# A change to a kernel

A Trainium2 kernel in Tile. Each change is traced through the code before it is run; then its result is given, and at the end why.

## The inputs

From the reference program:

~~~python
kernel_name = 'mk_conv_seq_d2_conv_nhwc64_547b87'
~~~

The reference program's inputs, by name, type and shape:

~~~text
x: float32 [8, 32, 32, 64]
L0_conv_W_curv: float32 [64, 64]
L0_conv_b_curv: float32 [64]
L0_conv_fn_gamma: float32 [64]
L0_conv_fn_beta: float32 [64]
L0_conv_W_det: float32 [64, 64]
L0_conv_b_det: float32 [64]
L0_conv_dw1: float32 [3, 3, 1, 64]
L0_conv_dw2: float32 [3, 3, 1, 64]
L0_conv_bn_gamma: float32 [64]
L0_conv_bn_beta: float32 [64]
L0_conv_W_coeff: float32 [128, 4]
L0_conv_b_coeff: float32 [4]
L0_conv_generators: float32 [4, 64, 64]
L0_conv_W_geo: float32 [384, 64]
L0_conv_b_geo: float32 [64]
L0_conv_W_hol: float32 [3, 64]
L0_conv_b_hol: float32 [64]
L0_conv_W_gate: float32 [64, 64]
L0_conv_b_gate: float32 [64]
L0_conv_layer_scale: float32 [64]
L1_conv_W_curv: float32 [64, 64]
L1_conv_b_curv: float32 [64]
L1_conv_fn_gamma: float32 [64]
L1_conv_fn_beta: float32 [64]
L1_conv_W_det: float32 [64, 64]
L1_conv_b_det: float32 [64]
L1_conv_dw1: float32 [3, 3, 1, 64]
L1_conv_dw2: float32 [3, 3, 1, 64]
L1_conv_bn_gamma: float32 [64]
L1_conv_bn_beta: float32 [64]
L1_conv_W_coeff: float32 [128, 4]
L1_conv_b_coeff: float32 [4]
L1_conv_generators: float32 [4, 64, 64]
L1_conv_W_geo: float32 [384, 64]
L1_conv_b_geo: float32 [64]
L1_conv_W_hol: float32 [3, 64]
L1_conv_b_hol: float32 [64]
L1_conv_W_gate: float32 [64, 64]
L1_conv_b_gate: float32 [64]
L1_conv_layer_scale: float32 [64]
~~~

## The kernel

This version passes the check below. Lines that stand in the diff are not repeated here, as marked.

~~~python
from contextlib import ExitStack
import concourse.bass as bass
import concourse.tile as tile
from concourse import mybir
from concourse._compat import with_exitstack
F32 = mybir.dt.float32
AF = mybir.ActivationFunctionType
ALU = mybir.AluOpType
B, HH, WW, D = 8, 32, 32, 64
S = HH * WW
NB = B // 2
CH = 512
G = 4
SHIFTS = (1, 2, 4)
EPS = 1e-6
P = 128
NW = 341
O1, O2, O3, O4 = 1, 5, 21, 85
VW = NW + 16
MT = ((0, 128), (128, 128), (256, 85))
M_GEO, M_GEOR, M_GN, M_GT, M_END = 6, 12, 15, 19, 23
NRAW = M_END * 64 + 8
B_CURV, B_DET, B_R, B_GATE, B_GEO, B_G, B_END = 0, 1, 2, 5, 6, 10, 14
(V_BCURV, V_GAMMA, V_BETA, V_BDET, V_BR, V_BNG, V_BNB, V_BGEO, V_BHOL, V_BGATE, V_LS, V_WH0) = (
    0, 1, 2, 3, 4, 7, 8, 9, 10, 11, 12, 13)
V_DW1, V_DW2, V_END = 14, 23, 32
C_ID, C_CEN, C_SEL, C_MV, C_MC, C_IDH, C_END = 0, 128, 256, 768, 770, 772, 804
K_MV, K_MC, K_IDH, K_END = 256, 258, 260, 292
# ... lines 29 to 34 stand in the diff
    dram = ctx.enter_context(tc.tile_pool(name="dram", bufs=2, space=bass.MemoryType.DRAM))
    ps = ctx.enter_context(tc.tile_pool(name="ps", bufs=5, space=bass.MemoryType.PSUM))
    acc = ctx.enter_context(tc.tile_pool(name="acc", bufs=3, space=bass.MemoryType.PSUM))
    counter = [0]
    def name(s):
        counter[0] += 1
        return f"{s}_{counter[0]}"
    def bank(s="ps"):
        return ps.tile([P, CH], F32, tag="ps", name=name(s))
    def small(s):
        return work.tile([P, CH], F32, tag="small", name=name(s), bufs=12)
# ... lines 46 to 73 stand in the diff
        return t[:, 1 + c * 16 : 17 + c * 16, 1 : WW + 1]
    def img(ap):
        return ap.rearrange("p (r w) -> p r w", w=WW)
    xr = x.rearrange("(h c p n) d -> c p h n d", h=2, c=2 * NB, p=P)
    outr = out.rearrange("(h c p n) d -> c p h (n d)", h=2, c=2 * NB, p=P)
# ... lines 79 to 99 stand in the diff
        L = Layer()
        rawt = wide(f"raw{li}")
        raw = rawt.rearrange("p g n -> p (g n)")[:, 0:NRAW]
# ... lines 103 to 123 stand in the diff
        kr = small("kr")[:, 0:192].rearrange("p (s d) -> p s d", s=3)
        tt(kk, geo[:, 1], m[:, M_GEOR : M_GEOR + 3], ALU.subtract)
# ... lines 126 to 175 stand in the diff
        for a0 in (0, 2):
            p2 = bank()
# ... lines 178 to 202 stand in the diff
                pws = [bank(), bank()]
                for i in range(half):
                    for rt in range(2):
# ... lines 206 to 212 stand in the diff
                                start=True,
                                stop=True,
                            )
                nw = n * half
                for rt in range(2):
                    evacuate(
                        W[:, :, dst + rt * nw : dst + (rt + 1) * nw],
                        pws[rt][:, 0 : nw * 8].rearrange("p (w j) -> p j w", j=8),
                    )
            letters = [bd[:, B_G + a] for a in range(G)]
            product(O2, letters, gw)
            product(O3, letters, w2)
            yield
            for ab in range(0, 16, 8):
                lefts = [w2[:, (i % 4) * 4 + i // 4, :] for i in range(ab, ab + 8)]
                product(O4 + 16 * ab, lefts, w2)
# ... lines 229 to 235 stand in the diff
                        start=(quarter == 0 and j == 0),
                        stop=(quarter == 3 and j == 7),
                    )
            yield
        for mi, mj in ((0, 1), (0, 2), (1, 2)):
# ... lines 241 to 256 stand in the diff
            )
# ... lines 258 to 270 stand in the diff
            xk = cols(q, c)
# ... lines 272 to 313 stand in the diff
        xn = [rows(XN, c) for c in range(2)]
        pd = [bank(), bank()]
        halves([(pd[c], L.bd[:, B_DET], xn[c], c, True, True) for c in range(2)])
# ... lines 317 to 393 stand in the diff
            )
        return u
    def apply(L, us, flips, more=()):
        pa = [bank(), bank()]
        for g in range(G):
            halves([(pa[c], L.bd[:, B_G + g], us[c][:, g], flips[c], g == 0, g == G - 1 and not more)
                    for c in range(2)])
        for i, pair in enumerate(more):
            halves([(pa[c], ident_on_halves, pair[c][0], pair[c][1], False, i == len(more) - 1) for c in range(2)])
        return pa
# ... lines 404 to 415 stand in the diff
            ct[:, 0:10, bs].unsqueeze(3).to_broadcast([P, 10, 4, 4]),
            ct[:, 1:11, bs].unsqueeze(2).to_broadcast([P, 10, 4, 4]),
            ALU.mult,
# ... lines 419 to 425 stand in the diff
        t2 = small("t2v")[:, 0:128].rearrange("p (j a b) -> p j a b", j=8, a=4)
        tt(
            t2,
            a1.unsqueeze(3).to_broadcast([P, 8, 4, 4]),
            b1.unsqueeze(2).to_broadcast([P, 8, 4, 4]),
            ALU.mult,
        )
        v2 = v[:, 0:8, O2:O3]
        tt(v2, a2, b2, ALU.add)
        tt(v2, v2, t2.rearrange("p j a b -> p j (a b)"), ALU.add)
        v3 = v[:, 0:8, O3:O4]
        tt(
            v3.rearrange("p j (a b) -> p j a b", a=4),
            a1.unsqueeze(3).to_broadcast([P, 8, 4, 16]),
            b2.unsqueeze(2).to_broadcast([P, 8, 4, 16]),
            ALU.mult,
        )
        t3 = small("t3v")
        tt(
            t3.rearrange("p (j a b) -> p j a b", j=8, b=4),
            a2.unsqueeze(3).to_broadcast([P, 8, 16, 4]),
            b1.unsqueeze(2).to_broadcast([P, 8, 16, 4]),
            ALU.mult,
        )
        tt(v3, v3, t3.rearrange("p (j c) -> p j c", j=8), ALU.add)
        tt(
            v[:, 0:8, O4:NW].rearrange("p j (a b) -> p j a b", a=16),
            a2.unsqueeze(3).to_broadcast([P, 8, 16, 16]),
            b2.unsqueeze(2).to_broadcast([P, 8, 16, 16]),
            ALU.mult,
# ... lines 456 to 482 stand in the diff
        for h in range(2):
# ... lines 484 to 570 stand in the diff
    for q in range(1, NB):
        load_chunk(q, 0)
        load_chunk(q, 1)
# ... lines 574 to 587 stand in the diff
    half = np.kron(np.eye(2), np.ones((64, 64)))
    c[:, C_CEN : C_CEN + 128] = np.eye(128) - half / 64
    for q in range(4):
        for h in range(2):
            for g in range(4):
                c[32 * q + 4 * h + g, C_SEL + g * 128 + h * 64 : C_SEL + g * 128 + (h + 1) * 64] = 1.0
    for h in range(2):
        c[h * 64 : (h + 1) * 64, C_MV + h] = 1.0 / 64
        c[h * 64 : (h + 1) * 64, C_MC + h] = 0.01 / 64
        for j in range(32):
            c[h * 64 + h * 32 + j, C_IDH + j] = 1.0
    return c
def _layer(np, inputs, li):
    w = {k[len(f"L{li}_conv_") :]: np.asarray(v) for k, v in inputs.items() if k.startswith(f"L{li}_conv_")}
    geo = w["W_geo"].reshape(6, 64, 64)
    mats = [w["W_curv"], w["W_det"]] + [np.roll(w["W_det"], s, axis=1) for s in SHIFTS] + [w["W_gate"]]
    mats += list(geo) + [np.roll(geo[2 * i + 1], s, axis=0) for i, s in enumerate(SHIFTS)]
    mats += list(w["generators"]) + [g.T for g in w["generators"]]
    mats += [w["W_coeff"][:64], w["W_coeff"][64:]]
    pack = np.concatenate(mats, axis=1)
    vecs = [w["b_curv"], w["fn_gamma"], w["fn_beta"], w["b_det"]] + [np.roll(w["b_det"], s) for s in SHIFTS]
    vecs += [w[n] for n in ("bn_gamma", "bn_beta", "b_geo", "b_hol", "b_gate", "layer_scale")] + [w["W_hol"][0]]
    vec = np.concatenate(
        [np.stack(vecs, axis=1), w["dw1"].reshape(9, 64).T, w["dw2"].reshape(9, 64).T], axis=1
    )
    bco = np.zeros((P, 1), np.float32)
    for q in range(4):
        for h in range(2):
            bco[32 * q + 4 * h : 32 * q + 4 * h + 4, 0] = w["b_coeff"]
    return {"pack": pack, "vec": vec, "whol": w["W_hol"].reshape(192), "bco": bco}
def kernel(**inputs):
    import numpy as _np
    import concourse.bacc as _bacc
    import concourse.tile as _tile
    from concourse import mybir as _mybir
    from concourse.bass_utils import run_bass_kernel_spmd as _run
    nc = _bacc.Bacc("TRN2", target_bir_lowering=False, num_devices=1)
    arrays = {}
    def given(name, a):
        a = _np.ascontiguousarray(a)
        arrays[name] = a
        return nc.dram_tensor(name, a.shape, _mybir.dt.from_np(a.dtype), kind="ExternalInput").ap()
    x = given("in_x", _np.asarray(inputs["x"]).reshape(B * S, D))
    consts = given("in_const", _constants(_np))
    layers = [_layer(_np, inputs, li) for li in range(2)]
    args = [[given(f"in_{n}{li}", w[n]) for li, w in enumerate(layers)] for n in ("pack", "vec", "whol", "bco")]
    out = nc.dram_tensor("out_0", (B * S, D), _mybir.dt.float32, kind="ExternalOutput").ap()
    with _tile.TileContext(nc) as tc:
        conv_seq_kernel(tc, x, consts, *args, out)
    r = _run(nc, [arrays], core_ids=[0])
    return _np.asarray(r.results[0]["out_0"]).reshape(B, HH, WW, D)
~~~

## The check

Each version is built for the chip and then run in the instruction-level simulator with its race detector on. The run must end, and the outputs must be finite and agree with the reference within bounds. A version can fail by a data race, a semaphore race, a deadlock, NaN or inf, wrong values, a read of memory that it has not written, or a refusal by the build. The simulator fills memory that was never written with NaN and refuses most reads of bytes that still belong to an earlier tile. Tile gives a tile its slot at its first write; tiles of one tag take their slots in the order in which the code first writes them, while other ready work may be reordered; a deadlock over slots is found when the kernel is built.

## Change 1, to the kernel above

~~~diff
--- before.py
+++ after.py
@@ -29,6 +29,14 @@
 @with_exitstack
 def conv_seq_kernel(ctx: ExitStack, tc: tile.TileContext, x, consts, packs, vecs, whols, bcoefs, out):
     nc = tc.nc
+    class InOrder:
+        def __init__(self, engine):
+            self.engine = engine
+        def __getattr__(self, op):
+            def issue(*args, **kwargs):
+                return tc.keep_in_program_order(getattr(self.engine, op)(*args, **kwargs))
+            return issue
+    pe, dve, act, pool, sp = (InOrder(e) for e in (nc.tensor, nc.vector, nc.scalar, nc.gpsimd, nc.sync))
     keep = ctx.enter_context(tc.tile_pool(name="keep", bufs=1))
     lay = ctx.enter_context(tc.tile_pool(name="lay", bufs=2))
     work = ctx.enter_context(tc.tile_pool(name="work", bufs=2))
@@ -46,28 +54,28 @@
     def wide(s):
         return work.tile([P, G, CH], F32, tag="wide", name=name(s), bufs=4)
     cst = keep.tile([P, K_END], F32, tag="cst", name="cst")
-    nc.sync.dma_start(cst[:, 0:256], consts[:, 0:256])
-    nc.scalar.dma_start(cst[:, 256:K_END], consts[:, C_MV:C_END])
+    sp.dma_start(cst[:, 0:256], consts[:, 0:256])
+    act.dma_start(cst[:, 256:K_END], consts[:, C_MV:C_END])
     ident = cst[:, C_ID : C_ID + 128]
     center = cst[:, C_CEN : C_CEN + 128]
     eps_t = keep.tile([P, 1], F32, tag="eps", name="eps_t")
-    nc.vector.memset(eps_t, EPS)
+    dve.memset(eps_t, EPS)
     mv = keep.tile([P, 2, 32], F32, tag="mv", name="mv")
-    nc.vector.memset(mv, 0.0)
+    dve.memset(mv, 0.0)
     sel = keep.tile([P, 4, 128], F32, tag="sel", name="sel")
-    nc.vector.memset(sel, 0.0)
+    dve.memset(sel, 0.0)
     for i in range(4):
-        nc.scalar.dma_start(sel[32 * i : 32 * i + 32, i, :], consts[32 * i : 32 * i + 32, C_SEL : C_SEL + 128])
+        act.dma_start(sel[32 * i : 32 * i + 32, i, :], consts[32 * i : 32 * i + 32, C_SEL : C_SEL + 128])
     for i in range(2):
-        nc.vector.tensor_copy(mv[:, i, 0:8:4], cst[:, K_MV + 2 * i : K_MV + 2 * i + 2])
+        dve.tensor_copy(mv[:, i, 0:8:4], cst[:, K_MV + 2 * i : K_MV + 2 * i + 2])
     X = keep.tile([P, NB * S], F32, tag="X", name="X")
     XNs = [keep.tile([P, HH + 2, WW + 2], F32, tag=f"XN{i}", name=f"XN{i}") for i in range(2)]
     Y1s = [keep.tile([P, HH + 2, WW + 2], F32, tag=f"Y{i}", name=f"Y{i}") for i in range(2)]
     for t in XNs + Y1s:
-        nc.gpsimd.memset(t[:, 0, :], 0.0)
-        nc.gpsimd.memset(t[:, HH + 1, :], 0.0)
-        nc.gpsimd.memset(t[:, 1 : HH + 1, 0], 0.0)
-        nc.gpsimd.memset(t[:, 1 : HH + 1, WW + 1], 0.0)
+        pool.memset(t[:, 0, :], 0.0)
+        pool.memset(t[:, HH + 1, :], 0.0)
+        pool.memset(t[:, 1 : HH + 1, 0], 0.0)
+        pool.memset(t[:, 1 : HH + 1, WW + 1], 0.0)
     def cols(q, c):
         return X[:, q * S + c * CH : q * S + (c + 1) * CH]
     def rows(t, c):
@@ -79,21 +87,21 @@
     def load_chunk(q, c):
         xin = work.tile([P, 4, 2, 64], F32, tag="small", name=name("xin"), bufs=12)
         for h in range(2):
-            (nc.sync, nc.scalar)[h].dma_start(xin[:, :, h, :], xr[2 * q + c, :, h])
+            (sp, act)[h].dma_start(xin[:, :, h, :], xr[2 * q + c, :, h])
         pt = bank()
         for n in range(4):
-            nc.tensor.transpose(pt[:, n * 128 : (n + 1) * 128], xin[:, n].rearrange("p h d -> p (h d)"), ident)
-        nc.vector.tensor_copy(
+            pe.transpose(pt[:, n * 128 : (n + 1) * 128], xin[:, n].rearrange("p h d -> p (h d)"), ident)
+        dve.tensor_copy(
             cols(q, c).rearrange("p (t n) -> p n t", n=4), pt.rearrange("p (n t) -> p n t", n=4)
         )
     def store_chunk(q, c):
         pt = bank()
         xv = cols(q, c).rearrange("p (t n) -> p n t", n=4)
         for n in range(4):
-            nc.tensor.transpose(pt[:, n * 128 : (n + 1) * 128], xv[:, n, :], ident)
+            pe.transpose(pt[:, n * 128 : (n + 1) * 128], xv[:, n, :], ident)
         yo = work.tile([P, 2, 256], F32, tag="small", name=name("yo"), bufs=12)
-        nc.scalar.copy(yo.rearrange("p h (n d) -> p h n d", n=4), pt.rearrange("p (n h d) -> p h n d", n=4, h=2))
-        nc.sync.dma_start(outr[2 * q + c], yo)
+        act.copy(yo.rearrange("p h (n d) -> p h n d", n=4), pt.rearrange("p (n h d) -> p h n d", n=4, h=2))
+        sp.dma_start(outr[2 * q + c], yo)
     class Layer:
         pass
     def prepare(li):
@@ -103,21 +111,21 @@
         vec = lay.tile([P, V_END], F32, tag="vec", name=f"vec{li}")
         rolled = small(f"rolled{li}")[:, 0:384].rearrange("p (s t d) -> p s t d", s=3, t=2)
         for h in range(2):
-            nc.sync.dma_start(raw[h * 64 : (h + 1) * 64, :], packs[li])
-            nc.scalar.dma_start(vec[h * 64 : (h + 1) * 64, :], vecs[li])
+            sp.dma_start(raw[h * 64 : (h + 1) * 64, :], packs[li])
+            act.dma_start(vec[h * 64 : (h + 1) * 64, :], vecs[li])
             for i, s in enumerate(SHIFTS):
                 g = packs[li][:, (M_GEO + 2 * i) * 64 : (M_GEO + 2 * i + 2) * 64].rearrange("p (t d) -> p t d", t=2)
-                nc.scalar.dma_start(rolled[h * 64 : h * 64 + 64 - s, i], g[s:64])
-                nc.scalar.dma_start(rolled[h * 64 + 64 - s : (h + 1) * 64, i], g[0:s])
+                act.dma_start(rolled[h * 64 : h * 64 + 64 - s, i], g[s:64])
+                act.dma_start(rolled[h * 64 + 64 - s : (h + 1) * 64, i], g[0:s])
         wh = lay.tile([P, 192], F32, tag="wh", name=f"wh{li}")
-        nc.scalar.dma_start(wh, whols[li].partition_broadcast(P))
+        act.dma_start(wh, whols[li].partition_broadcast(P))
         bco = lay.tile([8, 1], F32, tag="bco", name=f"bco{li}")
-        nc.scalar.dma_start(bco, bcoefs[li][0:8])
+        act.dma_start(bco, bcoefs[li][0:8])
         m = raw[:, 0 : M_END * 64].rearrange("p (m d) -> p m d", d=64)
         bd = lay.tile([P, B_END, 64], F32, tag="bd", name=f"bd{li}")
-        tt = nc.vector.tensor_tensor
-        nc.scalar.copy(bd[:, B_CURV : B_DET + 1], m[:, 0:2])
-        nc.scalar.copy(bd[:, B_GATE], m[:, 5])
+        tt = dve.tensor_tensor
+        act.copy(bd[:, B_CURV : B_DET + 1], m[:, 0:2])
+        act.copy(bd[:, B_GATE], m[:, 5])
         tt(bd[:, B_R : B_R + 3], m[:, 2:5], m[:, 1:2].to_broadcast([P, 3, 64]), ALU.add)
         geo = m[:, M_GEO : M_GEO + 6].rearrange("p (s t) d -> p t s d", t=2)
         kk = small("kk")[:, 0:192].rearrange("p (s d) -> p s d", s=3)
@@ -126,50 +134,46 @@
         tt(kk, kk, geo[:, 0], ALU.add)
         tt(kr, rolled[:, :, 1], geo[:, 1], ALU.subtract)
         tt(kr, kr, rolled[:, :, 0], ALU.add)
-        nc.vector.tensor_scalar_mul(bd[:, B_GEO : B_GEO + 3], kk, 0.5)
+        dve.tensor_scalar_mul(bd[:, B_GEO : B_GEO + 3], kk, 0.5)
         tt(kr, kr, kk, ALU.add)
         tt(kr[:, 0], kr[:, 0], kr[:, 1], ALU.add)
         tt(kr[:, 0], kr[:, 0], kr[:, 2], ALU.add)
-        nc.vector.tensor_scalar_mul(bd[:, B_GEO + 3], kr[:, 0], -0.5)
+        dve.tensor_scalar_mul(bd[:, B_GEO + 3], kr[:, 0], -0.5)
         ga = small("ga")[:, 0:256].rearrange("p (g d) -> p g d", g=G)
         tt(ga, m[:, M_GT : M_GT + G], m[:, M_GN : M_GN + G], ALU.subtract)
-        nc.vector.tensor_scalar_mul(bd[:, B_G : B_G + G], ga, 0.1)
+        dve.tensor_scalar_mul(bd[:, B_G : B_G + G], ga, 0.1)
         gw = lay.tile([P, G, 64], F32, tag="gw", name=f"gw{li}")
-        nc.vector.tensor_scalar_mul(gw, ga, -0.1)
+        dve.tensor_scalar_mul(gw, ga, -0.1)
         co = lay.tile([P, 3, 8], F32, tag="co", name=f"co{li}")
-        nc.vector.memset(co, 0.0)
+        dve.memset(co, 0.0)
         for h in range(2):
             r = slice(h * 64, (h + 1) * 64)
             for f in range(2):
                 o = 4 * (h ^ f)
-                nc.scalar.copy(co[r, f, o : o + 4], raw[r, M_END * 64 : M_END * 64 + 4])
-            nc.vector.tensor_scalar_mul(
+                act.copy(co[r, f, o : o + 4], raw[r, M_END * 64 : M_END * 64 + 4])
+            dve.tensor_scalar_mul(
                 co[r, 2, 4 * h : 4 * h + 4], raw[r, M_END * 64 + 4 : M_END * 64 + 8], 0.1
             )
         br = lay.tile([P, 3], F32, tag="br", name=f"br{li}")
         tt(br, vec[:, V_BR : V_BR + 3], vec[:, V_BDET : V_BDET + 1].to_broadcast([P, 3]), ALU.add)
         dw2 = lay.tile([P, 9], F32, tag="dw2", name=f"dw2_{li}")
-        nc.vector.tensor_scalar_mul(dw2, vec[:, V_DW2 : V_DW2 + 9], vec[:, V_BNG : V_BNG + 1])
+        dve.tensor_scalar_mul(dw2, vec[:, V_DW2 : V_DW2 + 9], vec[:, V_BNG : V_BNG + 1])
         hbc = lay.tile([P, 1], F32, tag="hbc", name=f"hbc{li}")
         tt(hbc, vec[:, V_BHOL : V_BHOL + 1], vec[:, V_BGEO : V_BGEO + 1], ALU.add)
         tt(hbc, hbc, vec[:, V_WH0 : V_WH0 + 1], ALU.add)
-        nc.vector.tensor_scalar_mul(wh, wh, 1.0 / (S * D))
+        dve.tensor_scalar_mul(wh, wh, 1.0 / (S * D))
         wh4 = lay.tile([P, 64], F32, tag="wh4", name=f"wh4_{li}")
-        nc.vector.tensor_scalar_mul(wh4, wh[:, 64:128], 0.5)
+        dve.tensor_scalar_mul(wh4, wh[:, 64:128], 0.5)
         L.vec, L.wh, L.wh4, L.bco, L.bd, L.co, L.gw, L.dw2, L.hbc, L.br = vec, wh, wh4, bco, bd, co, gw, dw2, hbc, br
         return L
     def v1(L, i):
         return L.vec[:, i : i + 1]
     def halves(specs):
-        first = True
         for h in range(2):
             for o, wt, mov, flip, start, stop in specs:
                 r = slice(h * 64, (h + 1) * 64)
                 t = (h ^ flip) * 64
-                ins = nc.tensor.matmul(o[t : t + 64], wt[r], mov[r], start=start, stop=stop)
-                if not first:
-                    tc.keep_in_program_order(ins)
-                first = False
+                pe.matmul(o[t : t + 64], wt[r], mov[r], start=start, stop=stop)
     def words(L):
         gw, bd = L.gw, L.bd
         w2 = wide("w2").rearrange("p g n -> p (g n)")[:, 0:1024].rearrange("p (w d) -> p w d", d=64)
@@ -178,25 +182,25 @@
             for a in (a0, a0 + 1):
                 halves([(p2[:, (a - a0) * 256 : (a - a0 + 1) * 256], bd[:, B_G + a], gw.rearrange("p g d -> p (g d)"),
                          0, True, True)])
-            nc.vector.tensor_copy(w2[:, a0 * 4 : a0 * 4 + 8, :].rearrange("p w d -> p (w d)"), p2)
+            dve.tensor_copy(w2[:, a0 * 4 : a0 * 4 + 8, :].rearrange("p w d -> p (w d)"), p2)
             yield
         pq = [acc.tile([P, CH], F32, tag="acc", name=name("pq")) for _ in MT]
         evacuated = [0]
         def evacuate(dst, src):
             evacuated[0] += 1
             if evacuated[0] % 2:
-                nc.scalar.copy(dst, src)
+                act.copy(dst, src)
             else:
-                nc.vector.tensor_copy(dst, src)
+                dve.tensor_copy(dst, src)
         for quarter in range(4):
             W = work.tile([P, 8, NW], F32, tag="v", name=name("W"))
             def js(jh):
                 j0 = jh * 32 + quarter * 8
                 return slice(j0, j0 + 8)
-            nc.gpsimd.tensor_copy(W[:, :, 0], cst[:, K_IDH + quarter * 8 : K_IDH + quarter * 8 + 8])
+            pool.tensor_copy(W[:, :, 0], cst[:, K_IDH + quarter * 8 : K_IDH + quarter * 8 + 8])
             for jh in range(2):
                 r = slice(jh * 64, (jh + 1) * 64)
-                nc.gpsimd.tensor_copy(W[r, :, O1:O2], gw[r, :, js(jh)].rearrange("p g j -> p j g"))
+                pool.tensor_copy(W[r, :, O1:O2], gw[r, :, js(jh)].rearrange("p g j -> p j g"))
             def product(dst, lefts, right):
                 n = right.shape[1]
                 half = len(lefts) // 2
@@ -206,7 +210,7 @@
                         left = lefts[rt * half + i]
                         r = slice(rt * 64, (rt + 1) * 64)
                         for jh in range(2):
-                            nc.tensor.matmul(
+                            pe.matmul(
                                 pws[rt][jh * 64 : (jh + 1) * 64, i * n * 8 : (i + 1) * n * 8],
                                 left[r],
                                 right[r, :, js(jh)],
@@ -229,7 +233,7 @@
                 yield
             for mi, (m0, mn) in enumerate(MT):
                 for j in range(8):
-                    nc.tensor.matmul(
+                    pe.matmul(
                         pq[mi][0:mn, m0:NW],
                         W[:, j, m0 : m0 + mn],
                         W[:, j, m0:NW],
@@ -241,16 +245,16 @@
             (m0, mn), (n0, nn) = MT[mi], MT[mj]
             t = small("mirror")
             evacuate(t[0:mn, 0:nn], pq[mi][0:mn, n0 : n0 + nn])
-            nc.tensor.transpose(pq[mj][0:nn, m0 : m0 + mn], t[0:mn, 0:nn], ident[0:mn, 0:mn])
+            pe.transpose(pq[mj][0:nn, m0 : m0 + mn], t[0:mn, 0:nn], ident[0:mn, 0:mn])
         T8 = lay.tile([P, 3, NW], F32, tag="T8", name=name("T8"))
         for mi, (m0, mn) in enumerate(MT):
             q, t = pq[mi][0:mn], T8[0:mn, mi]
-            nc.vector.tensor_copy(t[:, 0:1], q[:, 0:1])
-            nc.vector.tensor_scalar_mul(t[:, O1:O2], q[:, O1:O2], -1.0)
-            nc.vector.tensor_copy(
+            dve.tensor_copy(t[:, 0:1], q[:, 0:1])
+            dve.tensor_scalar_mul(t[:, O1:O2], q[:, O1:O2], -1.0)
+            dve.tensor_copy(
                 t[:, O2:O3].rearrange("p (a b) -> p a b", a=4), q[:, O2:O3].rearrange("p (b a) -> p a b", a=4)
             )
-            nc.vector.tensor_scalar_mul(
+            dve.tensor_scalar_mul(
                 t[:, O3:O4].rearrange("p (a b c) -> p a b c", a=4, b=4),
                 q[:, O3:O4].rearrange("p (c b a) -> p a b c", a=4, b=4),
                 -1.0,
@@ -258,13 +262,14 @@
             tv = t[:, O4:NW].rearrange("p (a b c d) -> p a b c d", a=4, b=4, c=4)
             qv = q[:, O4:NW].rearrange("p (d c b a) -> p a b c d", a=4, b=4, c=4)
             for a in range(4):
-                nc.scalar.copy(tv[:, a], qv[:, a])
+                act.copy(tv[:, a], qv[:, a])
         L.T8 = T8
         yield
     class Unit:
         pass
     def normalise(U):
         L, q, XN = U.L, U.q, U.XN
+        U.xf = exchanged(cols(q, 1), "xf")
         st = bank("st")
         U.cv = []
         for c in range(2):
@@ -272,42 +277,47 @@
             pc = bank()
             halves([(pc, L.bd[:, B_CURV], xk, 0, True, True)])
             cv = small("cv")
-            nc.scalar.activation(cv, pc, AF.Tanh, bias=v1(L, V_BCURV))
+            act.activation(cv, pc, AF.Tanh, bias=v1(L, V_BCURV))
             U.cv.append(cv)
             px = bank()
-            nc.tensor.matmul(px, center, xk, start=True, stop=True)
+            pe.matmul(px, center, xk, start=True, stop=True)
             sq = small("sq")
-            nc.scalar.activation(sq, px, AF.Square)
-            nc.scalar.copy(rows(XN, c), img(px))
+            act.activation(sq, px, AF.Square)
+            act.copy(rows(XN, c), img(px))
             t2 = small("t2")
-            nc.gpsimd.tensor_mul(t2, cv, cv)
+            pool.tensor_mul(t2, cv, cv)
             for i in range(4):
                 n = slice(i * 128, (i + 1) * 128)
-                nc.tensor.matmul(
+                pe.matmul(
                     st[32 * i : 32 * i + 32, c * 128 : (c + 1) * 128], mv[:, 0], sq[:, n], start=True, stop=True
                 )
             for i in range(4):
                 n = slice(i * 128, (i + 1) * 128)
-                nc.tensor.matmul(
+                pe.matmul(
                     st[32 * i : 32 * i + 32, 256 + c * 128 : 256 + (c + 1) * 128], mv[:, 1], t2[:, n],
                     start=True, stop=True,
                 )
-            yield
+            yield 1.8, None
         dev = small("dev")
-        nc.scalar.activation(dev, st, AF.Sqrt, bias=eps_t)
+        act.activation(dev, st, AF.Sqrt, bias=eps_t)
         rden = work.tile([P, 256], F32, tag="rden", name=name("rden"), bufs=2)
-        nc.vector.scalar_tensor_tensor(rden, dev[:, 256:512], 1.0, dev[:, 0:256], ALU.add, ALU.mult)
-        nc.vector.reciprocal(rden, rden)
+        dve.scalar_tensor_tensor(rden, dev[:, 256:512], 1.0, dev[:, 0:256], ALU.add, ALU.mult)
+        dve.reciprocal(rden, rden)
         for c in range(2):
             pr = bank()
             for i in range(4):
-                nc.tensor.matmul(
+                pe.matmul(
                     pr[:, i * 128 : (i + 1) * 128], sel[:, i], rden[:, c * 128 : (c + 1) * 128], start=True, stop=True
                 )
             xn = rows(XN, c)
-            nc.vector.tensor_mul(xn, xn, img(pr))
-            nc.scalar.activation(xn, xn, AF.Identity, bias=v1(L, V_BETA), scale=v1(L, V_GAMMA))
-        yield
+            dve.tensor_mul(xn, xn, img(pr))
+            act.activation(xn, xn, AF.Identity, bias=v1(L, V_BETA), scale=v1(L, V_GAMMA))
+        yield 1.8, None
+    def coefficients(U, c, f):
+        cb = work.tile([P, G, CH], F32, tag="cb", name=name("cb"), bufs=4)
+        for h in range(2):
+            sp.dma_start(cb[h * 64 : (h + 1) * 64], U.cd[h ^ f, :, c * CH : (c + 1) * CH].partition_broadcast(64))
+        return cb
     def features(U):
         L, q, XN = U.L, U.q, U.XN
         C8 = work.tile([8, S + 8], F32, tag="C8", name=name("C8"), bufs=1)
@@ -317,77 +327,71 @@
         sq = []
         for c in range(2):
             det = small("det")
-            nc.scalar.activation(det, pd[c], AF.Identity, bias=v1(L, V_BDET))
+            act.activation(det, pd[c], AF.Identity, bias=v1(L, V_BDET))
             sq.append(wide("sq"))
-            nc.scalar.activation(sq[c][:, 3], pd[c], AF.Square, bias=v1(L, V_BDET))
+            act.activation(sq[c][:, 3], pd[c], AF.Square, bias=v1(L, V_BDET))
             p8 = bank()
             o8 = p8[0:8, :]
-            nc.tensor.matmul(o8, L.co[:, c], det, start=True, stop=False)
-            nc.tensor.matmul(o8, L.co[:, 2], U.cv[c], start=False, stop=True)
-            nc.scalar.activation(C8[:, c * CH : (c + 1) * CH], o8, AF.Tanh, bias=L.bco)
-        yield
-        nc.vector.tensor_copy(C8[:, S : S + 8], C8[:, 0:8])
+            pe.matmul(o8, L.co[:, c], det, start=True, stop=False)
+            pe.matmul(o8, L.co[:, 2], U.cv[c], start=False, stop=True)
+            act.activation(C8[:, c * CH : (c + 1) * CH], o8, AF.Tanh, bias=L.bco)
+        yield 0.3, None
+        dve.tensor_copy(C8[:, S : S + 8], C8[:, 0:8])
         cd = dram.tile([2, G, S], F32, tag="cd", name=name("cd"), bufs=4)
-        nc.sync.dma_start(cd.rearrange("h g s -> (h g) s"), C8[:, 0:S])
-        U.cb = []
-        for c, f in ((0, 0), (1, 1), (1, 0)):
-            cb = work.tile([P, G, CH], F32, tag="cb", name=name("cb"), bufs=4)
-            for h in range(2):
-                nc.sync.dma_start(
-                    cb[h * 64 : (h + 1) * 64], cd[h ^ f, :, c * CH : (c + 1) * CH].partition_broadcast(64)
-                )
-            U.cb.append(cb)
+        sp.dma_start(cd.rearrange("h g s -> (h g) s"), C8[:, 0:S])
+        U.cd = cd
+        U.cb = [coefficients(U, 0, 0), coefficients(U, 1, 1)]
         pt = bank()
         for j in range(11):
-            nc.tensor.transpose(pt[:, j * 8 : j * 8 + 8], C8[:, j : j + 1017 : 8], ident[0:8, 0:8])
+            pe.transpose(pt[:, j * 8 : j * 8 + 8], C8[:, j : j + 1017 : 8], ident[0:8, 0:8])
         ct = work.tile([P, 11, 8], F32, tag="ct", name=name("ct"), bufs=2)
-        nc.vector.tensor_copy(ct.rearrange("p j c -> p (j c)"), pt[:, 0:88])
+        dve.tensor_copy(ct.rearrange("p j c -> p (j c)"), pt[:, 0:88])
         u1 = work.tile([P, 10, 8], F32, tag="u1", name=name("u1"), bufs=2)
-        nc.vector.tensor_add(u1, ct[:, 0:10], ct[:, 1:11])
+        dve.tensor_add(u1, ct[:, 0:10], ct[:, 1:11])
         U.ct, U.u1 = ct, u1
-        yield
+        yield 0.4, (U.n, "coefficients")
         for i in range(3):
             pr = [bank(), bank()]
             halves([(pr[c], L.bd[:, B_R + i], xn[c], c, True, True) for c in range(2)])
             for c in range(2):
-                nc.scalar.activation(sq[c][:, i], pr[c], AF.Square, bias=L.br[:, i : i + 1])
-            yield
+                act.activation(sq[c][:, i], pr[c], AF.Square, bias=L.br[:, i : i + 1])
+            yield 0.3, None
         pg = [bank(), bank()]
         for i in range(4):
             halves([(pg[c], L.bd[:, B_GEO + i], sq[c][:, i], c, i == 0, i == 3) for c in range(2)])
         U.geo = []
         for c in range(2):
             geo = work.tile([P, CH], F32, tag="GEO", name=name("GEO"), bufs=4)
-            nc.scalar.copy(geo, pg[c])
+            act.copy(geo, pg[c])
             U.geo.append(geo)
         U.geo[1] = exchanged(U.geo[1], "geof")
-        yield
+        yield 0.3, None
     def convolve(U):
         L, XN, Y1 = U.L, U.XN, U.Y1
         def tap(t, i):
             return t[:, i // 3 : i // 3 + HH, i % 3 : i % 3 + WW]
         xi, yi = XN[:, 1 : HH + 1, 1 : WW + 1], Y1[:, 1 : HH + 1, 1 : WW + 1]
-        nc.vector.tensor_scalar_mul(yi, tap(XN, 0), v1(L, V_DW1))
-        yield
+        dve.tensor_scalar_mul(yi, tap(XN, 0), v1(L, V_DW1))
+        yield 1.28, None
         for i in range(1, 9):
-            nc.vector.scalar_tensor_tensor(yi, tap(XN, i), v1(L, V_DW1 + i), yi, ALU.mult, ALU.add)
-            yield
-        nc.scalar.activation(xi, xi, AF.Identity, bias=v1(L, V_BNB), scale=-1.0)
+            dve.scalar_tensor_tensor(yi, tap(XN, i), v1(L, V_DW1 + i), yi, ALU.mult, ALU.add)
+            yield 1.28, None
+        act.activation(xi, xi, AF.Identity, bias=v1(L, V_BNB), scale=-1.0)
         for i in range(9):
-            nc.vector.scalar_tensor_tensor(xi, tap(Y1, i), L.dw2[:, i : i + 1], xi, ALU.mult, ALU.add)
-            yield
+            dve.scalar_tensor_tensor(xi, tap(Y1, i), L.dw2[:, i : i + 1], xi, ALU.mult, ALU.add)
+            yield 1.28, (U.n, "ctx") if i == 8 else None
     def exchanged(src, s):
         t = small(s)
         d = t if len(src.shape) == 2 else img(t)
         for h in range(2):
-            nc.sync.dma_start(d[h * 64 : (h + 1) * 64], src[(1 - h) * 64 : (2 - h) * 64])
+            sp.dma_start(d[h * 64 : (h + 1) * 64], src[(1 - h) * 64 : (2 - h) * 64])
         return t
     def spread(cb, xk):
         u = wide("u")
         if len(xk.shape) == 2:
-            nc.vector.tensor_mul(u, cb, xk.unsqueeze(1).to_broadcast([P, G, CH]))
+            dve.tensor_mul(u, cb, xk.unsqueeze(1).to_broadcast([P, G, CH]))
         else:
-            nc.vector.tensor_mul(
+            dve.tensor_mul(
                 u.rearrange("p g (r w) -> p g r w", w=WW),
                 cb.rearrange("p g (r w) -> p g r w", w=WW),
                 xk.unsqueeze(1).to_broadcast([P, G, CH // WW, WW]),
@@ -404,12 +408,12 @@
     idh = keep.tile([P, 64], F32, tag="idh", name="idh")
     for h in range(2):
         r = slice(h * 64, (h + 1) * 64)
-        nc.vector.tensor_copy(idh[r], ident[r, r])
+        dve.tensor_copy(idh[r], ident[r, r])
     ident_on_halves = idh
     def word_coefficients(U, b):
         ct, u1 = U.ct, U.u1
         bs = slice(4 * b, 4 * b + 4)
-        tt = nc.vector.tensor_tensor
+        tt = dve.tensor_tensor
         u2 = work.tile([P, 10, 4, 4], F32, tag="u2", name=name("u2"))
         tt(
             u2,
@@ -419,7 +423,7 @@
         )
         u2f = u2.rearrange("p j a b -> p j (a b)")
         v = work.tile([P, 8, NW], F32, tag="v", name=name("v"))
-        nc.gpsimd.memset(v[:, 0:8, 0:1], 1.0)
+        pool.memset(v[:, 0:8, 0:1], 1.0)
         a1, b1 = u1[:, 0:8, bs], u1[:, 2:10, bs]
         a2, b2 = u2f[:, 0:8], u2f[:, 2:10]
         tt(v[:, 0:8, O1:O2], a1, b1, ALU.add)
@@ -456,27 +460,32 @@
         )
         pv = work.tile([P, 4, VW], F32, tag="pv", name=name("pv"))
         for a, z, a_from in ((0, 112, 1), (112, P - 1, 113), (P - 1, P, 0)):
-            nc.sync.dma_start(pv[a:z, :, 0:NW], v[a_from : a_from + z - a, 0:4])
+            sp.dma_start(pv[a:z, :, 0:NW], v[a_from : a_from + z - a, 0:4])
         tt(pv[:, :, NW:VW], a2[:, 0:4], a2[:, 4:8], ALU.add)
-        tt(pv[:, :, 0:NW], pv[:, :, 0:NW], v[:, 0:4], ALU.add)
         return v, pv
-    def correlate(U, b, v, pv, mi):
+    def add_partners(vp):
+        v, pv = vp
+        dve.tensor_tensor(pv[:, :, 0:NW], pv[:, :, 0:NW], v[:, 0:4], ALU.add)
+    def correlate(U, v, pv, mi):
         m0, mn = MT[mi]
         n = VW if mi == 0 else NW
         pc = acc.tile([P, CH], F32, tag="acc", name=name("pc"))
         for j in range(4):
-            nc.tensor.matmul(pc[0:mn, 0:n], v[:, 4 + j, m0 : m0 + mn], pv[:, j, 0:n], start=(j == 0), stop=(j == 3))
+            pe.matmul(pc[0:mn, 0:n], v[:, 4 + j, m0 : m0 + mn], pv[:, j, 0:n], start=(j == 0), stop=(j == 3))
+        return pc
+    def contract(U, b, mi, pc):
+        mn = MT[mi][1]
         T8, R, R2, RC = U.L.T8, U.R, U.R2, U.RC
         dump = small("dump")
-        nc.vector.scalar_tensor_tensor(
+        dve.scalar_tensor_tensor(
             dump[0:mn, 0:NW], pc[0:mn, 0:NW], 1.0, T8[0:mn, mi], ALU.mult, ALU.mult, accum_out=R[0:mn, mi, b : b + 1]
         )
         if mi == 0:
-            nc.vector.scalar_tensor_tensor(
+            dve.scalar_tensor_tensor(
                 dump[0:1, NW:VW], pc[0:1, NW:VW], 1.0, T8[0:1, 0, O2:O3], ALU.mult, ALU.mult,
                 accum_out=R2[0:1, b : b + 1],
             )
-        nc.vector.tensor_mul(RC[0:mn, mi, b : b + 1], pc[0:mn, 0:1], T8[0:mn, mi, 0:1])
+        dve.tensor_mul(RC[0:mn, mi, b : b + 1], pc[0:mn, 0:1], T8[0:mn, mi, 0:1])
     def hol_bias(U):
         L, R, R2, RC = U.L, U.R, U.R2, U.RC
         ph = bank()
@@ -484,87 +493,77 @@
             o = ph[h * 64 : (h + 1) * 64, 0:1]
             bs = slice(h, h + 1)
             for mi, (m0, mn) in enumerate(MT):
-                nc.tensor.matmul(o, L.wh[0:mn, 128:192], R[0:mn, mi, bs], start=(mi == 0), stop=False)
-                nc.tensor.matmul(o, L.wh4[0:mn], RC[0:mn, mi, bs], start=False, stop=False)
-            nc.tensor.matmul(o, L.wh4[0:1], R[0:1, 0, bs], start=False, stop=False)
-            nc.tensor.matmul(o, L.wh[0:1, 0:64], R2[0:1, bs], start=False, stop=True)
+                pe.matmul(o, L.wh[0:mn, 128:192], R[0:mn, mi, bs], start=(mi == 0), stop=False)
+                pe.matmul(o, L.wh4[0:mn], RC[0:mn, mi, bs], start=False, stop=False)
+            pe.matmul(o, L.wh4[0:1], R[0:1, 0, bs], start=False, stop=False)
+            pe.matmul(o, L.wh[0:1, 0:64], R2[0:1, bs], start=False, stop=True)
         hb = work.tile([P, 1], F32, tag="hb", name=name("hb"))
-        nc.vector.tensor_scalar(hb, ph[:, 0:1], L.hbc, None, ALU.add)
+        dve.tensor_scalar(hb, ph[:, 0:1], L.hbc, None, ALU.add)
         return hb
-    def advance(U):
+    def advance(U, fill, until):
         L, q, XN = U.L, U.q, U.XN
         U.R = work.tile([P, 3, 2], F32, tag="R", name=name("R"))
         U.R2 = work.tile([1, 2], F32, tag="R2", name=name("R2"))
         U.RC = work.tile([P, 3, 2], F32, tag="RC", name=name("RC"))
-        cba, cbf, cbn = U.cb
+        until((U.n, "coefficients"))
+        cba, cbf = U.cb
+        cbn = coefficients(U, 1, 0)
         xs = [cols(q, c) for c in range(2)]
-        xf = exchanged(xs[1], "xf")
-        pa = apply(L, [spread(cba, xs[0]), spread(cbf, xf)], (0, 1))
-        yield
-        v0 = word_coefficients(U, 0)
-        yield
+        pa = apply(L, [spread(cba, xs[0]), spread(cbf, U.xf)], (0, 1))
+        v1_ = word_coefficients(U, 1)
+        fill(0.5)
         y1 = [small("y1"), small("y1")]
         us = []
         for c, cb in enumerate((cba, cbn)):
             us.append(spread(cb, pa[c]))
-            nc.scalar.mul(y1[c], pa[c], 300.0)
+            act.mul(y1[c], pa[c], 300.0)
         y1[1] = exchanged(y1[1], "y1f")
         pa = apply(L, us, (0, 1))
-        yield
-        v1_ = word_coefficients(U, 1)
+        pcs = [correlate(U, *U.v0, mi) for mi in range(3)]
+        fill(3.5)
         for mi in range(3):
-            correlate(U, 0, *v0, mi)
-        yield
+            contract(U, 0, mi, pcs[mi])
+        add_partners(v1_)
         y2 = [small("y2"), small("y2")]
         us = []
         for c, cb in enumerate((cba, cbf)):
             us.append(spread(cb, pa[c]))
-            nc.scalar.mul(y2[c], pa[c], -30.0)
+            act.mul(y2[c], pa[c], -30.0)
         pa = apply(L, us, (0, 1), more=([(y2[0], 0), (y2[1], 1)], [(y1[0], 0), (y1[1], 1)]))
-        yield
-        for mi in range(3):
-            correlate(U, 1, *v1_, mi)
+        pcs = [correlate(U, *v1_, mi) for mi in range(3)]
+        until((U.n, "ctx"))
         cx = [rows(XN, c) for c in range(2)]
         cf = exchanged(cx[1], "cf")
-        yield
+        fill(4)
+        for mi in range(3):
+            contract(U, 1, mi, pcs[mi])
         for c in range(2):
-            nc.vector.scalar_tensor_tensor(xs[c], pa[c], -0.001, xs[c], ALU.mult, ALU.add)
+            dve.scalar_tensor_tensor(xs[c], pa[c], -0.001, xs[c], ALU.mult, ALU.add)
+        us = [spread(cba, cx[0]), spread(cbf, cf)]
         hb = hol_bias(U)
-        yield
-        us = [spread(cba, cx[0]), spread(cbf, cf)]
         pa = apply(L, us, (0, 1), more=([(cx[0], 0), (cf, 1)], [(U.geo[0], 0), (U.geo[1], 1)]))
-        yield
+        fill(4)
+        gates = []
         for c in range(2):
             stream = small("stream")
-            nc.scalar.activation(stream, pa[c], AF.Identity, bias=hb)
+            act.activation(stream, pa[c], AF.Identity, bias=hb)
             pg = bank()
             halves([(pg, L.bd[:, B_GATE], stream, 0, True, True)])
             gate = small("gate")
-            nc.scalar.activation(gate, pg, AF.Sigmoid, bias=v1(L, V_BGATE))
-            nc.vector.scalar_tensor_tensor(gate, gate, v1(L, V_LS), stream, ALU.mult, ALU.mult)
-            nc.gpsimd.tensor_add(xs[c], xs[c], gate)
-            yield
+            act.activation(gate, pg, AF.Sigmoid, bias=v1(L, V_BGATE))
+            gates.append((gate, stream))
+        until((U.n + 1, "first v"))
+        for c, (gate, stream) in enumerate(gates):
+            dve.scalar_tensor_tensor(gate, gate, v1(L, V_LS), stream, ALU.mult, ALU.mult)
+            pool.tensor_add(xs[c], xs[c], gate)
         if U.last:
             for c in range(2):
                 store_chunk(q, c)
-        yield
-    def weave(main, side, ratio):
-        for _ in main:
-            for _ in range(ratio):
-                if next(side, 0) == 0:
-                    pass
-        for _ in side:
-            pass
-    def chain(*gs):
-        for g in gs:
-            yield from g
     units = []
     for n in range(2 * NB):
         U = Unit()
         U.n, U.q, U.last, U.XN, U.Y1 = n, n % NB, n >= NB, XNs[n % 2], Y1s[n % 2]
         units.append(U)
-    def begin(U):
-        return chain(normalise(U), features(U), convolve(U))
     load_chunk(0, 0)
     load_chunk(0, 1)
     Ls = [prepare(0)]
@@ -574,14 +573,35 @@
     Ls.append(prepare(1))
     for U in units:
         U.L = Ls[U.n // NB]
-    weave(begin(units[0]), words(Ls[0]), 1)
-    for n, U in enumerate(units):
-        sides = []
-        if n + 1 < len(units):
-            sides.append(begin(units[n + 1]))
-        if n == 1:
-            sides.append(words(Ls[1]))
-        weave(advance(U), chain(*sides), 3)
+    def others():
+        for n, U in enumerate(units):
+            yield from normalise(U)
+            yield from features(U)
+            if n == 0:
+                for step in words(Ls[0]):
+                    yield 1.0, None
+            yield from convolve(U)
+            U.v0 = word_coefficients(U, 0)
+            yield 5.7, None
+            add_partners(U.v0)
+            yield 1.5, (n, "first v")
+            if n == 1:
+                for step in words(Ls[1]):
+                    yield 1.0, None
+    side = others()
+    done = set()
+    def fill(us):
+        while us > 0:
+            t, what = next(side, (1000.0, None))
+            us -= t
+            done.add(what)
+    def until(what):
+        while what not in done and what[0] < len(units):
+            t, w_ = next(side)
+            done.add(w_)
+    for U in units:
+        until((U.n, "first v"))
+        advance(U, fill, until)
 def _constants(np):
     c = np.zeros((P, C_END), np.float32)
     c[:, C_ID : C_ID + 128] = np.eye(128)
~~~

### Trace

1. The hunks in order.
 - `InOrder` wraps all five engines; every instruction passes through `tc.keep_in_program_order`.
 - Setup, load, store, `prepare`: engine renames only. `halves` drops its `first` flag, so all its matmuls are kept in order.
 - `words`: renames. Its tags are wide, ps, v, acc and small.
 - `normalise`: issues `U.xf` early (small); yields become (time, label) pairs.
 - `coefficients` is new (cb, 4 slots); `features` makes two cb and stores `U.cd`.
 - `convolve`: labels only. `word_coefficients` loses the add of v into pv, which becomes `add_partners`.
 - `correlate` is split into `correlate` (writes one acc tile per call) and `contract` (reads it on dve).
 - `advance` is straight code with `fill` and `until`; `weave`, `chain` and `begin` go; `others` is one side generator.

2. Is a moved name used before it is written? `U.cd` and `U.cb` are set before the yield labelled `(U.n, "coefficients")`, and `until((U.n, "coefficients"))` precedes `cba, cbf = U.cb`. `U.v0` is set and `add_partners(U.v0)` issued before `(n, "first v")`, which the driver awaits before `advance`. `U.xf` is set on the first step of `normalise`. `v1_` gets `add_partners` before its correlate. T8 of layer 0 comes out of `words(Ls[0])`, which runs before unit 0's convolve. No unwritten name is met.

3. Does the split add leave pv unwritten? Columns 0:NW come from the three DMAs: rows 0-111 from 1-112, 112-126 from 113-127, and 127 from 0. NW:VW come from the kept `tt`. All 128 rows are covered, and the add follows.

4. With every engine in program order, a slot request waits for releases, and the work on one engine cannot overtake. So each tag must have a free slot in code order. Take cb (4 slots): a unit holds cba, cbf and cbn, and the next unit's `features` takes two. cbn is last read by the second `spread`, before `fill(3.5)`. Only `fill(0.5)` lies earlier, and it runs one step: 1.8 of `normalise`, or 1.0 of `words`. Then 2 + 2 = 4 fits.

5. Take ps (5 banks). During a fill main holds two (pa). `normalise` adds st, pc and px, giving 5. `features` adds pd twice and p8, giving 5. `product` adds pws twice, giving 4. The ones carried over a yield are only st and pa, and `pg` in the gates makes at most 4. This tag closes.

6. Take acc (3 slots). Users are `correlate` (three at a time) and `pq` in `words` (three, held across all four quarters). Does `words(Ls[1])` meet live `pcs`? First, where the generator stands. In `advance(units[0])` the fills are 0.5, 3.5, 4 and 4, while unit 1's convolve alone is 18 × 1.28, about 23. So the generator is still short of first v when `until((1, "first v"))` runs, and that stops exactly at the yield labelled so. The next item is `if n == 1: for step in words(Ls[1])`, each step costing 1.0.

7. `advance(units[1])`: the coefficients label is already in `done`.
 - `fill(0.5)`: step 1, p2 for a0 = 0. 0.5 − 1 < 0, stop.
 - `pcs = [correlate(U, *U.v0, mi) ...]`: three acc tiles written.
 - `fill(3.5)`: step 2, p2 for a0 = 2 (2.5 left). Step 3, quarter 0's W with O2 and O3 (1.5). Step 4, O4 with ab = 0 (0.5). Step 5, O4 with ab = 8 (−0.5). Each ab ends in its own `yield`, so it stops just before the pq matmuls.
 - `contract(U, 0, mi, pcs[mi])`: the three acc slots are released in code order. This first overlap closes.

8. Next in the same call: `pcs = [correlate(U, *v1_, mi) for mi in range(3)]` takes all three acc slots again. `until((1, "ctx"))` is already met. Then `fill(4)`:
 - step 6: `pe.matmul(pq[mi][0:mn, m0:NW], W[:, j, ...], ...)`, quarter 0, the first write of pq (3 left);
 - step 7: quarter 1, W, O2 and O3 products (2);
 - step 8: ab = 0 (1); step 9: ab = 8 (0, stop).
 Only after this come `contract(U, 1, mi, pcs[mi])`, the readers that free acc.

9. Is there a way out? pq[0] needs a fourth acc slot while three tiles wait for `contract`, a dve instruction. On dve, `contract` stands after the quarter 1 evacuations. `evacuate` alternates act and dve, and each `product` evacuates twice (rt 0 and 1), so one of the two is `dve.tensor_copy` from a pws bank. That bank is filled by quarter 1's `pe.matmul`, which stands after the pq matmul on pe.

10. The cycle is: pe at pq[0] waits for the slot; the slot waits for `contract` on dve; dve waits behind a `tensor_copy` of quarter 1; that copy waits for a pe matmul behind pq[0]. Before the change only some matmuls were kept in order, so dve could take the release early; now `dve` is an `InOrder`. The Trainium skill (PSUM page) also gives VectorE a strict FIFO queue, so the hardware would not break the cycle.

11. Could the W slots alter the picture? Tag v has two: v0's correlate precedes quarter 0's W, and v1_'s correlate precedes quarter 1's W. Quarter 1's W can take v1_'s slot, so v adds no escape and no earlier stop.

12. Remaining places. small (12): xf, two cv, sq, t2 and the y pairs stay near or below twelve in code order, and no overlap as plain as acc shows. C8 with one slot is used and finished within `features` and its DMA. XN and Y1 alternate by n % 2, and Tile tracks those accesses, so no race appears.

13. Forecast: wrong data and NaN have no opening, but the acc tag is over-asked in unit 1's `fill(4)`, and the cycle follows from fixed step counts and fixed order, independent of the schedule. The build should find a slot deadlock.

Verdict before the run: it deadlocks (chance of passing: 4 in 100).

### Result

The version deadlocked.

~~~text
DeadlockException: Deadlock detected!
Tile pq_244_1458 (needed by I-1592, InstMatmult from kernel.py::37) is waiting for a slot of tag 'acc' of pool 'acc' (bufs=3); all of that tag's slots are held by pc_265_1574, pc_266_1579, pc_267_1584.
Tile W_287_1769 (needed by I-1770, InstTensorCopy from kernel.py::37) is waiting for a slot of tag 'v' of pool 'work' (bufs=2); all of that tag's slots are held by W_247_1461, W_269_1616.
If the tiles on a line above must be live at the same time, raise bufs= for their tag or give some of them another tag.
  line 655, in kernel: with _tile.TileContext(nc) as tc:
~~~

## Trying a fix

Steps 8 to 10 found it. `pq_244_1458`, first written by I-1592, needs an acc slot while `pc_265_1574`, `pc_266_1579` and `pc_267_1584` await `contract`. `W_287_1769`, at I-1770, waits for tag v behind the same stall. `words(Ls[1])` must run while no `pcs` are live.

~~~diff
--- before.py
+++ after.py
@@ -582,11 +582,11 @@
                     yield 1.0, None
             yield from convolve(U)
+            if n == 1:
+                for step in words(Ls[1]):
+                    yield 1.0, None
             U.v0 = word_coefficients(U, 0)
             yield 5.7, None
             add_partners(U.v0)
             yield 1.5, (n, "first v")
-            if n == 1:
-                for step in words(Ls[1]):
-                    yield 1.0, None
     side = others()
     done = set()
~~~

The fills of `advance(units[0])` take three steps of `normalise`, all of `features` and six of the 18 `convolve` steps. The moved words therefore run wholly inside `until((1, "first v"))`, after both `contract` groups: pq gets three free acc slots, and no v is live beside W. Two gates and two streams stay live in small, well under 12. Later units repeat unit 0's pattern. A miscounted tag or a hidden late fault remains the risk. Chance of passing: 87 in 100.

The patched version passed the check.

The run confirms that moving the steps of `words(Ls[1])` ends the slot deadlock; the patched version was not run on a chip. The cause's "must run while no `pcs` are live" is too wide: it concerns at most the stretch from the first `pq` write to the last `pq` read. The patch cures the fault and keeps the program order, but gives up the overlap of these words with the fills of `advance(units[1])`. `words(Ls[0])` needs no change. The forecast's list for small is incomplete: unit 1's `xf` and `geof` are live across the moved words too, which makes six with the two gates and two streams.

## Why change 1 failed

The rule comes from the text of the check (Tile gives a slot at the first write; a tag's tiles are first written in code order) and from `InOrder`, which keeps each engine in program order. With each engine kept in program order, a first write that finds every slot of its tag held stalls its engine until a release. It deadlocks when the readers that would release a slot stand, on their own engine, behind work that needs what the stalled engine has still to issue.

In the passing kernel the contraction stood inside `correlate`, with no yield between writer and reader, and layer 1's `words` followed 27 side steps, past both correlates.

On a chip. The build stops while the instructions are being ordered, so no program exists and nothing reaches a chip.

The trace in hindsight. Steps 6 to 10 decided it, and their fill counts recount correctly.

Step 10 is false on the earlier version: "so dve could take the release early". There the contraction already stood inside `correlate`, before any yield; at three side steps per yield only 15 had run before the second correlate, and layer 1's `words` began after 27.

Step 1 is false in "Its tags are wide, ps, v, acc and small": `words` also writes T8.

Step 4 is too strict in "each tag must have a free slot in code order": a reader on another engine may still free the slot if nothing before it waits for the stalled engine, which is why step 9 is needed.

Step 12's "near or below twelve" for small is an estimate, never counted. The patched version built, so the tag closes in its order, which is not a count for the failing one. Step 11 holds: W_269 did get a slot.

To carry over. When a change puts every engine in program order and separates a tile's writer from its reader with a call that issues other work, run that work's steps by number. Check whether it asks for more slots of the same tag than are free before the reader is issued, and whether the reader's engine must first do work that waits for the stalled engine.
